# Two gated attention layers with ternary-weight feed-forward blocks over eight batches

A Trainium2 kernel in Tile, and a series of changes to it. Each change is traced through the code, then its result is given.

The kernel runs eight batches of 256 rows through two layers, each with an attention part and a gated feed-forward part whose weights are quantized to three values on chip. Queries and keys are split into a high and a low part, stashed in DRAM scratch tiles and loaded back as stacked operands for the score matmuls. `timeline` interleaves the steps of many jobs by position, so key and value work, weight quantization, attention heads and feed-forward chunks of different batches overlap. Tags with one to four slots in SBUF pools, and eight PSUM banks shared by `ps` with `ps0` and later `ps1`, hold the working tiles. The scheduler orders every engine and DMA from the recorded reads and writes of each tile.

## The inputs

The reference program's inputs, by name, type and shape:

~~~text
x: float32 [8, 256, 512]
ctx_2048: float32 [8, 256, 512]
g_xattn: float32 [2]
g_ffn: float32 [2]
L0_ffn_w_gate_up: float32 [4096, 512]
L0_ffn_w_proj: float32 [512, 2048]
L1_xattn_q_w: float32 [512, 512]
L1_xattn_q_b: float32 [512]
L1_xattn_k_w: float32 [512, 512]
L1_xattn_k_b: float32 [512]
L1_xattn_v_w: float32 [512, 512]
L1_xattn_v_b: float32 [512]
L1_xattn_k_img_w: float32 [512, 512]
L1_xattn_k_img_b: float32 [512]
L1_xattn_v_img_w: float32 [512, 512]
L1_xattn_v_img_b: float32 [512]
L1_xattn_o_w: float32 [512, 512]
L1_xattn_o_b: float32 [512]
L1_xattn_norm_q_w: float32 [512]
L1_xattn_norm_k_w: float32 [512]
L1_xattn_norm_k_img_w: float32 [512]
L1_ffn_w_norm: float32 [512]
L1_ffn_w_gv: float32 [4096, 512]
L1_ffn_w_out: float32 [512, 2048]
~~~

## The kernel

This version passes the check below.

~~~python
from contextlib import ExitStack
import concourse.bass as bass
import concourse.tile as tile
from concourse import mybir
from concourse.masks import make_causal_mask, make_identity
from concourse._compat import with_exitstack
F32 = mybir.dt.float32
F32R = mybir.dt.float32r
F16 = mybir.dt.float16
BF = mybir.dt.bfloat16
F8 = mybir.dt.float8e4
U8 = mybir.dt.uint8
U16 = mybir.dt.uint16
AF = mybir.ActivationFunctionType
ALU = mybir.AluOpType
AX = mybir.AxisListType
PSUM = bass.MemoryType.PSUM
DRAM = bass.MemoryType.DRAM
P = 128
B, S, D = 8, 256, 512
NT = B * S // P
NH, HD = 16, 32
DC = D // P
HID = 4 * D
HC = HID // P
GROUP = 64
LN_EPS = 1e-5
MAGIC = 12582912.0
MIN_SCALE = 172 * 2.0**-34
QW = 1024
UP0 = 2.0**10
H0 = 2.0**-21
CAUSAL = [(0, 0), (1, 0), (1, 1)]
FULL = [(0, 0), (0, 1), (1, 0), (1, 1)]
@with_exitstack
def flamingo_kernel(
    ctx: ExitStack,
    tc: tile.TileContext,
    x: bass.AP,
    cx: bass.AP,
    cxT: bass.AP,
    g_xattn: bass.AP,
    g_ffn: bass.AP,
    guT: bass.AP,
    projT: bass.AP,
    q_wT: bass.AP,
    k_wT: bass.AP,
    v_wT: bass.AP,
    o_wT: bass.AP,
    q_b: bass.AP,
    k_b: bass.AP,
    v_b: bass.AP,
    o_b: bass.AP,
    nq_w: bass.AP,
    nk_w: bass.AP,
    n_w: bass.AP,
    gvT: bass.AP,
    outT: bass.AP,
    out: bass.AP,
):
    nc = tc.nc
    xf = x.rearrange("b s d -> (b s) d")
    of = out.rearrange("b s d -> (b s) d")
    const = ctx.enter_context(tc.tile_pool(name="const", bufs=1))
    small = ctx.enter_context(tc.tile_pool(name="small", bufs=4))
    resid = ctx.enter_context(tc.tile_pool(name="resid", bufs=1))
    att = ctx.enter_context(tc.tile_pool(name="att", bufs=2))
    dram = ctx.enter_context(tc.tile_pool(name="dram", bufs=1, space=DRAM))
    ps = ctx.enter_context(tc.tile_pool(name="ps", bufs=1, space=PSUM))
    BANKS = {"s": 3, "o": 1}
    part_ps = {}
    def bank(tag, shape=(P, 512), dtype=F32, name=None):
        pool, n = (ps, BANKS[tag]) if tag in BANKS else part_ps[tag]
        return pool.tile(list(shape), dtype, tag=tag, name=name or tag, bufs=n)
    def banks(stack, name, **tags):
        pool = stack.enter_context(
            tc.tile_pool(name=name, bufs=1, space=PSUM, reuse_waits="tile")
        )
        part_ps.clear()
        part_ps.update({tag: (pool, n) for tag, n in tags.items()})
    xs = {}
    def load_x(b, pool):
        for i in (2 * b, 2 * b + 1):
            xs[i] = pool.tile([P, D], F32, tag=f"x{i}", name=f"x{i}")
            nc.sync.dma_start(out=xs[i], in_=xf[i * P : (i + 1) * P, :])
    gates = const.tile([P, 4], F32, name="gates")
    nc.scalar.dma_start(out=gates[:, 0:2], in_=g_xattn.partition_broadcast(P))
    nc.scalar.dma_start(out=gates[:, 2:4], in_=g_ffn.partition_broadcast(P))
    tg = const.tile([P, 4], F32, name="tg")
    nc.scalar.activation(tg, gates, AF.Tanh)
    tg_h0 = const.tile([P, 1], F32, name="tg_h0")
    nc.vector.tensor_scalar_mul(tg_h0, tg[:, 2:3], H0)
    ident = const.tile([P, P], F32, name="ident")
    make_identity(nc, ident)
    ident_b = const.tile([P, P], BF, name="ident_b")
    make_identity(nc, ident_b)
    mask_b = const.tile([P, P], BF, name="mask_b")
    make_causal_mask(nc, mask_b, mask_val=-1e30)
    ones = const.tile([P, P], F32, name="ones")
    nc.gpsimd.memset(ones, 1.0)
    junk = const.tile([P, D], BF, name="junk")
    mhalf = const.tile([P, 4], F32, name="mhalf")
    nc.gpsimd.memset(mhalf, -0.5)
    blk = const.tile([P, P], BF, name="blk")
    nc.vector.memset(blk, 0.0)
    nc.vector.memset(blk[0:GROUP, 0:GROUP], 1.0 / GROUP)
    nc.vector.memset(blk[GROUP:P, GROUP:P], 1.0 / GROUP)
    def rsqrt(src, n, mult, add):
        t = small.tile([P, 4], F32, tag="rs_t", name="rs_t")
        nc.vector.tensor_scalar(t[:, :n], src, mult, add, ALU.mult, ALU.add)
        r = small.tile([P, 4], F32, tag="rs_r", name="rs_r")
        nc.gpsimd.tensor_tensor(r[:, :n], t[:, :n], mhalf[:, :n], ALU.pow)
        return r
    def moments(tiles):
        mv = small.tile([P, 2, 2], F32, tag="ln_mv", name="ln_mv")
        for i, t in enumerate(tiles):
            st = small.tile([P, 6], F32, tag="ln_st", name="ln_st")
            nc.vector.bn_stats(st, t)
            nc.vector.bn_aggr(mv[:, i, :], st)
        return mv
    def layernorm(tiles, pool, tag, square=1.0, by_pool=False):
        n = len(tiles)
        mv = moments(tiles)
        if by_pool:
            nc.vector.tensor_scalar_mul(mv[:, :n, 0], mv[:, :n, 0], -1.0)
        r = rsqrt(mv[:, :n, 1], n, square, square * LN_EPS)
        ys = []
        for i, t in enumerate(tiles):
            y = pool.tile([P, D], F32, tag=tag, name=tag)
            eng, op = (nc.gpsimd, ALU.add) if by_pool else (nc.vector, ALU.subtract)
            eng.tensor_scalar(y, t, mv[:, i, 0:1], r[:, i : i + 1], op, ALU.mult)
            ys.append(y)
        return ys
    def transposed(tag, src):
        pt = bank(tag, (P, DC, P), name="turned")
        for c in range(DC):
            nc.tensor.transpose(pt[:, c, :], src[:, c * P : (c + 1) * P], ident)
        return pt
    def scratch(name):
        return dram.tile([4, 2, HD, DC * S], F32, name=name)
    def parts(qc, cols, src):
        nc.scalar.copy(qc[:, 0, :, cols], src)
        nc.vector.tensor_tensor(
            qc[:, 1, :, cols], src, qc[:, 0, :, cols].bitcast(F32), ALU.subtract
        )
    def new_parts():
        return att.tile([P, 2, DC, S], F32R, tag="qc", name="qc", bufs=1)
    def stash(qc, dst):
        for k in range(2):
            nc.sync.dma_start(
                out=dst[:, k], in_=qc[:, k].rearrange("p g t -> p (g t)").bitcast(F32)
            )
    def stack(src, r, is_key):
        tag = "ks" if is_key else "qs"
        t = att.tile([P, DC, S], F32R, tag=tag, name=tag, bufs=2)
        tf = t.rearrange("p g t -> p (g t)").bitcast(F32)
        if is_key:
            for k in range(2):
                nc.sync.dma_start(
                    out=tf[64 * k : 64 * (k + 1)],
                    in_=src[r, k].unsqueeze(0).broadcast_to([2, HD, DC * S]),
                )
        else:
            nc.sync.dma_start(
                out=tf,
                in_=src[r].rearrange("k d f -> (k d) f").unsqueeze(0).broadcast_to([2, 64, DC * S]),
            )
        return t
    def new_values(pool, ones_too=True):
        v = pool.tile([P, 2, NH, 3, HD + 1], BF, tag="v", name="v")
        if ones_too:
            nc.gpsimd.memset(v[:, :, :, 1:3, HD : HD + 1], 0.0)
            nc.gpsimd.memset(v[:, :, :, 0, HD : HD + 1], 1.0)
        return v
    def value_parts(v, kb, src, pool, tag):
        def heads(t):
            return t.rearrange("p (h d) -> p h d", d=HD)
        part = [v[:, kb, :, k, 0:HD] for k in range(3)]
        nc.scalar.copy(part[0], heads(src))
        rest = pool.tile([P, D], F32, tag=tag, name="rest", bufs=2)
        nc.gpsimd.tensor_tensor(heads(rest), heads(src), part[0], ALU.subtract)
        nc.scalar.copy(part[1], heads(rest))
        nc.gpsimd.tensor_tensor(part[2], heads(rest), part[1], ALU.subtract)
    class Attention:
        def __init__(self, b, blocks, name, by_pool=()):
            self.by_pool = by_pool
            self.b, self.blocks = b, blocks
            self.causal = len(blocks) == 3
            self.qd = scratch(f"qd{name}_{b}")
            self.st, self.p, self.pT = {}, {}, {}
            self.o = None
        def stacks(self, r):
            self.st[r] = stack(self.qd, r, False), stack(self.kd, r, True)
        def scores(self, n):
            r, g = n // DC, n % DC
            if g == 0:
                if r == 0:
                    self.og = att.tile([P, 4, DC, 2, HD + 1], F32, tag="og", name="og", bufs=2)
                self.st.pop(r - 1, None)
                if r + 1 < 4:
                    self.stacks(r + 1)
            qs, ks = self.st[r]
            s = bank("s", (P, 2, S))
            for qb in range(2):
                nc.tensor.matmul(
                    s[:, qb, :],
                    lhsT=qs[:, g, qb * P : (qb + 1) * P],
                    rhs=ks[:, g, :],
                    start=True,
                    stop=not self.causal,
                )
                if self.causal:
                    nc.tensor.matmul(
                        s[:, qb, qb * P : (qb + 1) * P],
                        lhsT=ident_b,
                        rhs=mask_b,
                        start=False,
                        stop=True,
                    )
            nm = small.tile([P, 2], F32, tag="nm", name="nm")
            p = att.tile([P, len(self.blocks) * P], F32, tag="p", name="p", bufs=3)
            if self.causal:
                for qb in range(2):
                    nc.vector.tensor_reduce(
                        nm[:, qb : qb + 1], s[:, qb, 0 : (qb + 1) * P], AX.X, ALU.max, negate=True
                    )
            else:
                nc.vector.tensor_reduce(nm, s, AX.X, ALU.max, negate=True)
            at = 0
            for qb in range(2):
                w = P * (qb + 1) if self.causal else S
                nc.scalar.activation(
                    p[:, at : at + w], s[:, qb, 0:w], AF.Exp, bias=nm[:, qb : qb + 1]
                )
                at += w
            self.p[n] = s, p
        def turn(self, n):
            (s, p), k = self.p.pop(n), len(self.blocks)
            pt = s.rearrange("p q (k c) -> p (q k) c", c=P)[:, 0:k]
            for i in range(k):
                nc.tensor.transpose(pt[:, i, :], p[:, i * P : (i + 1) * P], ident)
            pT = att.tile([P, 2, k, P], F16, tag="pT", name="pT", bufs=3)
            nc.scalar.activation(pT[:, 0], pt, AF.Copy, scale=2.0**15)
            if n in self.by_pool:
                scaled = p.rearrange("p (k c) -> p k c", c=P)
                nc.scalar.activation(scaled, pt, AF.Copy, scale=2.0**15)
                nc.gpsimd.tensor_tensor(pT[:, 1], scaled, pT[:, 0], ALU.subtract)
            else:
                nc.vector.scalar_tensor_tensor(
                    pT[:, 1], pt, 2.0**15, pT[:, 0], ALU.mult, ALU.subtract
                )
            self.pT[n] = pT
        def weigh(self, n):
            pT, r, g = self.pT.pop(n), n // DC, n % DC
            if g % 2 == 0:
                self.o = bank("o", (P, 2, 2, 3, HD + 1))
            for qb in range(2):
                mine = [i for i, block in enumerate(self.blocks) if block[0] == qb]
                for i in mine:
                    for k in range(2):
                        nc.tensor.matmul(
                            self.o[:, g % 2, qb],
                            lhsT=pT[:, k, i, :],
                            rhs=self.v[:, self.blocks[i][1], 4 * g + r],
                            start=(i == mine[0] and k == 0),
                            stop=(i == mine[-1] and k == 1),
                        )
            if g % 2 == 1:
                nc.vector.tensor_reduce(
                    self.og[:, r, g - 1 : g + 1].rearrange("p g q c -> p (g q) c"),
                    self.o.rearrange("p g q k c -> p (g q) c k"),
                    AX.X,
                    ALU.add,
                )
        def head(self, n):
            if n < NH:
                self.scores(n)
            if 1 <= n <= NH:
                self.turn(n - 1)
            if 2 <= n:
                self.weigh(n - 2)
        def heads(self):
            return [lambda n=n: self.head(n) for n in range(NH + 2)]
        def attended(self, gate=None):
            w = small.tile([P, 4, DC, 2], F32, tag="w", name="w", bufs=2)
            nc.vector.reciprocal(w, self.og[:, :, :, :, HD])
            if gate is not None:
                nc.vector.tensor_scalar_mul(w, w, gate)
            ts = []
            for qb in range(2):
                t = att.tile([P, D], F32, tag="ao", name="ao", bufs=2)
                nc.gpsimd.tensor_tensor(
                    t.rearrange("p (g r d) -> p r g d", g=DC, r=4),
                    self.og[:, :, :, qb, 0:HD],
                    w[:, :, :, qb].unsqueeze(3).broadcast_to([P, 4, DC, HD]),
                    ALU.mult,
                )
                ts.append(t)
            self.t = ts
    class Attention0(Attention):
        def __init__(self, b):
            super().__init__(b, CAUSAL, "0")
            self.kd = kd0[b]
        def ready(self):
            def values():
                self.v = new_values(att)
                c = att.tile([P, 2, D], F32, tag="c", name="c", bufs=1)
                nc.sync.dma_start(out=c, in_=cx[self.b].rearrange("(k p) d -> p k d", p=P))
                for kb in range(2):
                    value_parts(self.v, kb, c[:, kb, :], att, "ao")
            def norm():
                rows = [xs[2 * self.b], xs[2 * self.b + 1]]
                self.y = layernorm(rows, att, "y", float(HD))
            def keys():
                c = att.tile([P, DC, S], F32, tag="c", name="cT", bufs=1)
                nc.sync.dma_start(out=c, in_=cxT[self.b].rearrange("(c p) s -> p c s", p=P))
                qc = new_parts()
                parts(qc, slice(0, S), c)
                stash(qc, self.kd)
            def turn(i):
                if i == 0:
                    self.qc = new_parts()
                parts(self.qc, slice(i * P, (i + 1) * P), transposed("s", self.y[i]))
                if i == 1:
                    stash(self.qc, self.qd)
            return [keys, norm, values, lambda: turn(0), lambda: turn(1)]
        def done(self):
            def add():
                for i, t in enumerate(self.t):
                    xt = xs[2 * self.b + i]
                    nc.gpsimd.tensor_tensor(xt, xt, t, ALU.add)
            return [lambda: self.attended(tg[:, 0:1]), add]
    def linear(tag, srcT, i, w):
        pl = bank(tag, name="lin")
        for c in range(DC):
            nc.tensor.matmul(
                pl,
                lhsT=srcT[:, c, i * P : (i + 1) * P],
                rhs=w(c),
                start=(c == 0),
                stop=(c == DC - 1),
            )
        return pl
    def normed(src, w, bias, nw, dst, pool, lin, tag, to="y1", by_pool=False):
        ts, st = [], {}
        def first(i):
            if i == 0:
                st["ss"] = small.tile([P, 2], F32, tag="ss", name="ss")
            t = pool.tile([P, D], F32, tag=lin, name="lin", bufs=2)
            nc.vector.tensor_tensor(t, linear(to, src(), i, w), bias(), ALU.add)
            nc.scalar.activation(junk, t, AF.Square, accum_out=st["ss"][:, i : i + 1])
            ts.append(t)
        def scale():
            r = rsqrt(st["ss"], 2, 1.0 / D, 1e-6)
            for i, t in enumerate(ts):
                if by_pool:
                    nc.gpsimd.tensor_scalar(t, t, r[:, i : i + 1], 0.0, ALU.mult, ALU.add)
                    nc.gpsimd.tensor_tensor(t, t, nw(), ALU.mult)
                else:
                    nc.vector.scalar_tensor_tensor(t, t, r[:, i : i + 1], nw(), ALU.mult, ALU.mult)
        def turn(i):
            if i == 0:
                st["qc"] = new_parts()
            parts(st["qc"], slice(i * P, (i + 1) * P), transposed(tag, ts[i]))
            if i == 1:
                stash(st["qc"], dst)
        return [lambda: first(0), lambda: first(1), scale, lambda: turn(0), lambda: turn(1)]
    def load_w(pool, name, wT):
        w = pool.tile([P, DC, D], F32, tag=f"w{name}", name=f"w{name}")
        nc.sync.dma_start(out=w, in_=wT.rearrange("(c p) o -> p c o", p=P))
        return lambda c: w[:, c, :]
    def load_row(pool, name, row):
        t = pool.tile([P, D], F32, tag=f"r{name}", name=f"r{name}")
        nc.scalar.dma_start(out=t, in_=row.partition_broadcast(P))
        return t
    def timeline(*jobs):
        steps = [
            (a + (z - a) * (n + 0.5) / len(job), j, step)
            for j, (a, z, job) in enumerate(jobs)
            for n, step in enumerate(job)
        ]
        for _, _, step in sorted(steps, key=lambda e: e[:2]):
            step()
    kd0 = [scratch(f"kd0_{b}") for b in range(B)]
    kd1 = [scratch(f"kd1_{b}") for b in range(B)]
    vd1 = [dram.tile([P, 2 * NH * 3 * (HD + 1)], BF, name=f"vd1_{b}") for b in range(B)]
    gvq = [[dram.tile([P, HID], U8, name=f"gvq{c}{k}") for k in range(2)] for c in range(DC)]
    outq = [dram.tile([P, 4 * D], U8, name=f"outq{c}") for c in range(4)]
    w0ctx = ExitStack()
    banks(w0ctx, "ps0", gu=2, y0=1, y1=1)
    w0p = w0ctx.enter_context(tc.tile_pool(name="w0", bufs=1))
    wgu = [w0p.tile([P, 2 * HID], BF, tag=f"gu{c}", name=f"gu{c}") for c in range(DC)]
    wpr = [w0p.tile([P, 2 * D], F32R, tag=f"pr{c}", name=f"pr{c}") for c in range(HC // 2)]
    units0 = [
        (guT[c * P : (c + 1) * P, j : j + QW], wgu[c][:, j : j + QW])
        for k in range(HID // QW)
        for c in range(DC)
        for j in (k * QW, HID + k * QW)
    ] + [
        (projT[2 * c * P : 2 * (c + 1) * P, :].rearrange("(a p) d -> p a d", p=P), wpr[c])
        for c in range(HC // 2)
    ]
    def quantize0(src, dst, work):
        w = work.tile([P, QW], BF, tag="w", name="w", bufs=3)
        wv = w if len(src.shape) == 2 else w.rearrange("p (a d) -> p a d", d=D)
        nc.gpsimd.dma_start(out=wv, in_=src)
        a = work.tile([P, QW], BF, tag="wa", name="wa", bufs=2)
        nc.scalar.activation(a, w, AF.Abs)
        s = work.tile([P, QW], BF, tag="ws", name="ws", bufs=2)
        for k in range(QW // 512):
            cols = slice(k * 512, (k + 1) * 512)
            mean = bank("gu", name="mean")
            nc.tensor.matmul(mean, lhsT=blk, rhs=a[:, cols], start=True, stop=True)
            nc.scalar.copy(s[:, cols], mean)
        nc.vector.tensor_scalar_max(s, s, MIN_SCALE)
        nc.vector.tensor_tensor(s, s, a, ALU.subtract)
        m = work.tile([P, QW], BF, tag="wm", name="wm", bufs=2)
        nc.vector.tensor_tensor(m, s, a, ALU.is_lt)
        nc.vector.tensor_tensor(s, a, s, ALU.add)
        nc.scalar.activation(w, w, AF.Sign)
        nc.gpsimd.tensor_tensor(m, m, w, ALU.mult)
        nc.vector.tensor_tensor(dst, s, m, ALU.mult)
    att0 = {}
    with tc.tile_pool(name="p1", bufs=1, side="right") as p1:
        def keys_values(b):
            st = {}
            def load():
                cT = p1.tile([P, DC, S], F32, tag="cT", name="cT", bufs=2)
                nc.sync.dma_start(out=cT, in_=cxT[b].rearrange("(c p) s -> p c s", p=P))
                st["cT"] = cT
            def values(kb):
                if kb == 0:
                    st["v"] = new_values(p1)
                t = p1.tile([P, D], F32, tag="lin", name="lin", bufs=2)
                nc.vector.tensor_tensor(t, linear("y1", st["cT"], kb, wv), rvb, ALU.add)
                value_parts(st["v"], kb, t, p1, "lin")
                if kb == 1:
                    nc.sync.dma_start(out=vd1[b], in_=st["v"].rearrange("p k h j c -> p (k h j c)"))
            keys = normed(lambda: st["cT"], lambda c: wk(c), lambda: rkb, lambda: rnk, kd1[b], p1, "lin", "y0")
            return [load, *keys, lambda: values(0), lambda: values(1)]
        kv = [step for b in range(B) for step in keys_values(b)]
        kv.pop(0)()
        wk, wv = load_w(p1, "k", k_wT), load_w(p1, "v", v_wT)
        for b in range(2):
            load_x(b, resid)
        rkb, rvb, rnk = load_row(p1, "kb", k_b), load_row(p1, "vb", v_b), load_row(p1, "nk", nk_w)
        for b in range(B):
            att0[b] = Attention0(b)
        quants = [lambda u=u: quantize0(*u, p1) for u in units0]
        a = att0[0]
        a, z = att0[0], att0[1]
        timeline(
            (0.0, 1.0, kv),
            (0.0, 1.0, quants),
            (0.05, 0.2, a.ready()),
            (0.25, 0.26, [lambda: a.stacks(0)]),
            (0.3, 0.7, a.heads()),
            (0.72, 0.76, a.done()),
            (0.4, 0.6, z.ready()),
            (0.7, 0.71, [lambda: z.stacks(0)]),
            (0.75, 1.0, z.heads()[:7]),
        )
    resid2 = ctx.enter_context(tc.tile_pool(name="resid2", bufs=1, side="right", reuse_waits="tile"))
    mid = ctx.enter_context(tc.tile_pool(name="mid", bufs=1, side="right", reuse_waits="tile"))
    for b in range(2, B):
        load_x(b, resid2)
    class Feed0:
        def __init__(self, b):
            self.b = b
        def ready(self):
            def norm():
                rows = [xs[2 * self.b], xs[2 * self.b + 1]]
                self.y = layernorm(rows, att, "y", UP0**-2)
            def turn():
                self.xT = work.tile([P, 2, DC, S], F16, tag="xT", name="xT", bufs=2)
                for i, y in enumerate(self.y):
                    hi, lo = (self.xT[:, k, :, i * P : (i + 1) * P] for k in range(2))
                    pt = transposed("gu", y)
                    nc.scalar.copy(hi, pt)
                    nc.vector.tensor_tensor(lo, pt, hi, ALU.subtract)
            return [norm, turn]
        def hidden(self, c):
            if c == 0:
                self.acc = work.tile([P, S], F32, tag="acc", name="acc", bufs=2)
                self.ys = [bank("y0"), bank("y1")]
            gu = bank("gu", (P, 2, S))
            for k in range(2):
                j = k * HID + c * P
                for dc in range(DC):
                    for part in range(2):
                        nc.tensor.matmul(
                            gu[:, k, :],
                            lhsT=wgu[dc][:, j : j + P],
                            rhs=self.xT[:, part, dc, :],
                            start=(dc == 0 and part == 0),
                            stop=(dc == DC - 1 and part == 1),
                        )
            t = work.tile([P, S], F32, tag="t", name="t", bufs=2)
            nc.scalar.activation(t, gu[:, 0, :], AF.Tanh, scale=0.5 / UP0)
            nc.vector.scalar_tensor_tensor(t, t, 1.0, gu[:, 0, :], ALU.add, ALU.mult)
            h = work.tile([P, S], F32, tag="h", name="h", bufs=2)
            nc.vector.tensor_tensor(h, t, gu[:, 1, :], ALU.mult)
            hs = work.tile([P, 2, S], F32R, tag="hs", name="hs", bufs=3)
            nc.scalar.copy(hs[:, 0, :], h)
            nc.gpsimd.tensor_tensor(hs[:, 1, :], h, hs[:, 0, :].bitcast(F32), ALU.subtract)
            sq = self.acc if c == 0 else work.tile([P, S], F32, tag="sq", name="sq", bufs=2)
            nc.scalar.activation(sq, h, AF.Square, scale=H0)
            if c > 0:
                nc.gpsimd.tensor_tensor(self.acc, self.acc, sq, ALU.add)
            return hs
        def project(self, c, hs):
            for i in range(2):
                for part in range(2):
                    nc.tensor.matmul(
                        self.ys[i],
                        lhsT=hs[:, part, i * P : (i + 1) * P],
                        rhs=wpr[c // 2][:, (c % 2) * D : (c % 2 + 1) * D],
                        start=(c == 0 and part == 0),
                        stop=(c == HC - 1 and part == 1),
                    )
        def chunk(self, c):
            last = self.hs if c > 0 else None
            if c < HC:
                self.hs = self.hidden(c)
            if last is not None:
                self.project(c - 1, last)
            if c == HC:
                self.done()
        def chunks(self):
            return [lambda c=c: self.chunk(c) for c in range(HC + 1)]
        def done(self):
            ssq = bank("gu", (P, 2), name="ssq")
            for i in range(2):
                nc.tensor.matmul(
                    ssq[:, i : i + 1],
                    lhsT=self.acc[:, i * P : (i + 1) * P],
                    rhs=ones[:, 0:1],
                    start=True,
                    stop=True,
                )
            r = rsqrt(ssq, 2, 1.0 / HID, 2.0**-23)
            rg = small.tile([P, 2], F32, tag="rgf", name="rgf")
            nc.vector.tensor_scalar_mul(rg, r[:, 0:2], tg_h0)
            for i in range(2):
                xt = xs[2 * self.b + i]
                nc.vector.scalar_tensor_tensor(xt, self.ys[i], rg[:, i : i + 1], xt, ALU.mult, ALU.add)
    units1 = [
        (gvT[c * P : (c + 1) * P, j : j + QW], gvq[c][j // HID][:, j % HID : j % HID + QW], 0)
        for c in range(DC)
        for j in range(0, 2 * HID, QW)
    ] + [
        (
            outT[2 * c * P : 2 * (c + 1) * P, :].rearrange("(a p) d -> p a d", p=P),
            outq[c // 2][:, (c % 2) * QW : (c % 2 + 1) * QW],
            1,
        )
        for c in range(HC // 2)
    ]
    l1sum = const.tile([P, len(units1)], F32, name="l1sum")
    winv = const.tile([P, 2], F32, name="winv")
    wscale = const.tile([P, 2], F32, name="wscale")
    def load1(u):
        src = units1[u][0]
        w = mid.tile([P, QW], F32, tag="w1", name="w1", bufs=2)
        wv = w if len(src.shape) == 2 else w.rearrange("p (a d) -> p a d", d=D)
        nc.sync.dma_start(out=wv, in_=src)
        return w
    def measure1(u):
        w = load1(u)
        junk = mid.tile([P, QW], BF, tag="q1", name="junk1", bufs=1)
        nc.scalar.activation(junk, w, AF.Abs, accum_out=l1sum[:, u : u + 1])
    def scales1():
        n = 2 * HID * DC // QW
        sums = small.tile([P, 2], F32, tag="wsum", name="wsum")
        nc.vector.tensor_reduce(sums[:, 0:1], l1sum[:, 0:n], AX.X, ALU.add)
        nc.vector.tensor_reduce(sums[:, 1:2], l1sum[:, n:], AX.X, ALU.add)
        total = bank("gu", (P, 2), name="total")
        nc.tensor.matmul(total, lhsT=ones, rhs=sums, start=True, stop=True)
        for k, m in enumerate((2 * HID * D, HID * D)):
            nc.vector.tensor_scalar(
                winv[:, k : k + 1], total[:, k : k + 1], 1.0 / m, 1e-5, ALU.mult, ALU.max
            )
        nc.vector.reciprocal(wscale, winv)
    def quantize1(u):
        w = load1(u)
        _, dst, k = units1[u]
        nc.gpsimd.tensor_scalar(w, w, wscale[:, k : k + 1], MAGIC, ALU.mult, ALU.add)
        q = mid.tile([P, QW], BF, tag="q1", name="q1", bufs=1)
        nc.gpsimd.tensor_scalar(q, w, 1.0, -MAGIC, ALU.mult, ALU.add)
        q8 = mid.tile([P, QW], F8, tag="q8", name="q8", bufs=2)
        nc.vector.tensor_scalar(q8, q, 1.0, -1.0, ALU.min, ALU.max, saturate=False)
        nc.sync.dma_start(out=dst, in_=q8.bitcast(U8))
    class Attention1(Attention):
        def __init__(self, b):
            super().__init__(b, FULL, "1", range(1, NH, 2))
            self.kd = kd1[b]
        def turned(self, src):
            dT = att.tile([P, DC, S], F32, tag="c", name="xT1", bufs=1)
            for i, t in enumerate(src):
                nc.scalar.copy(dT[:, :, i * P : (i + 1) * P], transposed("s", t))
            return dT
        def ready(self):
            def norm():
                rows = [xs[2 * self.b], xs[2 * self.b + 1]]
                self.y = layernorm(rows, att, "y", by_pool=True)
            def turn():
                self.xT = self.turned(self.y)
            def values():
                self.v = new_values(att, False)
                nc.sync.dma_start(out=self.v.rearrange("p k h j c -> p (k h j c)"), in_=vd1[self.b])
            return [norm, turn, *normed(lambda: self.xT, lambda c: wq(c), lambda: rqb, lambda: rnq, self.qd, att, "ao", "s", "s" if self.b == 0 else "y1", True), values]
        def done(self):
            def turn():
                self.oT = self.turned(self.t)
            def add(i):
                xt = xs[2 * self.b + i]
                nc.gpsimd.tensor_tensor(xt, xt, rob, ALU.add)
                pl = linear("y1", self.oT, i, wo)
                nc.vector.scalar_tensor_tensor(xt, pl, tg[:, 1:2], xt, ALU.mult, ALU.add)
            return [self.attended, turn, lambda: add(0), lambda: add(1)]
    n1 = len(units1)
    wq = rqb = rnq = None
    att1 = [Attention1(b) for b in range(B)]
    with tc.tile_pool(name="f0", bufs=2, side="right", reuse_waits="tile") as work:
        feed0 = [Feed0(b) for b in range(B)]
        def open_queries():
            nonlocal wq, rqb, rnq
            halves = [mid.tile([P, 2, D], F32, tag="w1", name=f"wq{k}", bufs=2) for k in range(2)]
            for k in range(2):
                nc.sync.dma_start(
                    out=halves[k],
                    in_=q_wT[2 * k * P : 2 * (k + 1) * P, :].rearrange("(c p) o -> p c o", p=P),
                )
            wq = lambda c: halves[c // 2][:, c % 2, :]
            rqb = mid.tile([P, D], F32, tag="q1", name="rqb", bufs=1)
            nc.sync.dma_start(out=rqb, in_=q_b.partition_broadcast(P))
            rnq = load_row(mid, "nq", nq_w)
            nc.vector.tensor_scalar_mul(rnq, rnq, HD**-0.5)
        jobs = [
            (0.0, 2.5, [lambda u=u: measure1(u) for u in range(n1)]),
            (2.5, 2.6, [scales1]),
            (2.6, 6.0, [lambda u=u: quantize1(u) for u in range(n1)]),
            (5.9, 6.0, [open_queries]),
            (6.1, 6.5, att1[0].ready()),
            (6.55, 6.56, [lambda: att1[0].stacks(0)]),
            (6.7, 7.5, att1[0].heads()),
        ]
        for b in range(B):
            jobs.append((b, b + 1, feed0[b].chunks()))
            if b + 1 < B:
                heads = att0[b + 1].heads()
                jobs += [
                    (b - 0.4, b + 0.4, heads) if b else (0.0, 0.4, heads[7:]),
                    (b + 0.42, b + 0.5, att0[b + 1].done()),
                    (b + 0.6, b + 0.61, feed0[b + 1].ready()[:1]),
                    (b + 0.9, b + 0.91, feed0[b + 1].ready()[1:]),
                ]
            if b + 2 < B:
                jobs += [
                    (b + 0.05, b + 0.3, att0[b + 2].ready()),
                    (b + 0.45, b + 0.46, [lambda b=b: att0[b + 2].stacks(0)]),
                ]
        for step in feed0[0].ready():
            step()
        timeline(*jobs)
    w0ctx.close()
    banks(ctx, "ps1", gu=2, y0=1, y1=1)
    w1p = ctx.enter_context(tc.tile_pool(name="w1", bufs=1, reuse_waits="tile"))
    wo = load_w(w1p, "o", o_wT)
    rob = load_row(w1p, "ob", o_b)
    nc.vector.tensor_scalar_mul(rob, rob, tg[:, 1:2])
    nw = load_row(w1p, "nw", n_w)
    wgv = [[w1p.tile([P, HID], F8, tag=f"gv{c}{k}", name=f"gv{c}{k}") for k in range(2)] for c in range(DC)]
    wout = [w1p.tile([P, 4, D], F8, tag=f"ou{c}", name=f"ou{c}") for c in range(4)]
    for c in range(DC):
        for k in range(2):
            nc.scalar.dma_start(out=wgv[c][k].bitcast(U8), in_=gvq[c][k])
    for c in range(4):
        nc.scalar.dma_start(out=wout[c].rearrange("p a d -> p (a d)").bitcast(U8), in_=outq[c])
    work = ctx.enter_context(tc.tile_pool(name="f1", bufs=2, side="right", reuse_waits="tile"))
    wide = ctx.enter_context(tc.tile_pool(name="f1w", bufs=2, reuse_waits="tile"))
    def rounded(dst, src, sc):
        n = src.shape[-1]
        for k in range(0, n, 1024):
            cols = slice(k, min(n, k + 1024))
            nc.vector.tensor_scalar(src[:, cols], src[:, cols], sc, MAGIC, ALU.mult, ALU.add)
            nc.gpsimd.tensor_scalar(dst[:, cols], src[:, cols], 1.0, -MAGIC, ALU.mult, ALU.add)
    def scale8(amax):
        inv = small.tile([P, 1], F32, tag="s8i", name="s8i")
        nc.vector.tensor_scalar(inv, amax, 1e-5, 1.0 / 127.0, ALU.max, ALU.mult)
        sc = small.tile([P, 1], F32, tag="s8", name="s8")
        nc.vector.reciprocal(sc, inv)
        return sc, inv
    class Feed1:
        def __init__(self, i):
            self.i = i
        def ready(self):
            def norm():
                xt = xs[self.i]
                mv = moments([xt])
                m, var = mv[:, 0, 0:1], mv[:, 0, 1:2]
                r = rsqrt(var, 1, 1.0, LN_EPS)[:, 0:1]
                nc.vector.tensor_scalar_mul(m, m, -1.0)
                y = work.tile([P, D], F32, tag="yr", name="yr", bufs=2)
                nc.gpsimd.tensor_scalar(y, xt, m, r, ALU.add, ALU.mult)
                v2 = small.tile([P, 1], F32, tag="v2", name="v2")
                nc.vector.scalar_tensor_tensor(v2, r, r, var, ALU.mult, ALU.mult)
                r2 = rsqrt(v2, 1, 1.0, 1e-5)[:, 0:1]
                z = work.tile([P, D], F32, tag="z", name="z", bufs=2)
                nc.gpsimd.tensor_tensor(z, y, nw, ALU.mult)
                amax = small.tile([P, 1], F32, tag="amax", name="amax")
                nc.vector.tensor_reduce(amax, z, AX.X, ALU.max, apply_absolute_value=True)
                nc.vector.tensor_tensor(amax, amax, r2, ALU.mult)
                sc, inv = scale8(amax)
                nc.vector.tensor_tensor(sc, sc, r2, ALU.mult)
                self.zq = work.tile([P, D], BF, tag="zq", name="zq", bufs=2)
                rounded(self.zq, z, sc)
                nc.gpsimd.tensor_scalar(y, y, tg[:, 3:4], 0.0, ALU.mult, ALU.add)
                nc.gpsimd.tensor_tensor(xt, xt, y, ALU.add)
                self.back = small.tile([P, 3], F32, tag="back", name="back")
                back = self.back
                nc.vector.tensor_tensor(back[:, 0:1], inv, winv[:, 0:1], ALU.mult)
                nc.vector.tensor_scalar_mul(back[:, 1:2], back[:, 0:1], 0.5)
                nc.vector.tensor_tensor(back[:, 2:3], back[:, 0:1], back[:, 1:2], ALU.mult)
            def turn():
                pt = bank("gu", (P, DC, P), BF, name="zt")
                for c in range(DC):
                    nc.tensor.transpose(pt[:, c, :], self.zq[:, c * P : (c + 1) * P], ident_b)
                self.zT = work.tile([P, DC, P], BF, tag="zT", name="zT", bufs=2)
                nc.vector.tensor_copy(self.zT, pt)
            return [norm, turn]
        def glu(self, k):
            if k == 0:
                self.u = wide.tile([P, HID], F32, tag="u", name="u", bufs=2)
                self.amax = small.tile([P, HID // S], F32, tag="umax", name="umax")
            gu = bank("gu", (P, 2, S))
            for half in range(2):
                for c in range(DC):
                    nc.tensor.matmul(
                        gu[:, half, :],
                        lhsT=self.zT[:, c, :],
                        rhs=wgv[c][1 - half][:, k * S : (k + 1) * S],
                        start=(c == 0),
                        stop=(c == DC - 1),
                    )
            t = work.tile([P, S], F32, tag="t1", name="t1", bufs=2)
            nc.scalar.activation(t, gu[:, 0, :], AF.Tanh, scale=self.back[:, 1:2])
            nc.vector.scalar_tensor_tensor(t, t, 1.0, gu[:, 0, :], ALU.add, ALU.mult)
            cols = self.u[:, k * S : (k + 1) * S]
            nc.vector.tensor_tensor(cols, t, gu[:, 1, :], ALU.mult)
            nc.vector.tensor_reduce(
                self.amax[:, k : k + 1], cols, AX.X, ALU.max, apply_absolute_value=True
            )
        def glus(self):
            return [lambda k=k: self.glu(k) for k in range(HID // S)]
        def done(self):
            def quantize():
                amax = small.tile([P, 1], F32, tag="amax", name="amax")
                nc.vector.tensor_reduce(amax, self.amax, AX.X, ALU.max)
                nc.vector.tensor_tensor(amax, amax, self.back[:, 2:3], ALU.mult)
                sc, self.inv = scale8(amax)
                nc.vector.tensor_tensor(sc, sc, self.back[:, 2:3], ALU.mult)
                self.uq = wide.tile([P, HID], BF, tag="uq", name="uq", bufs=1)
                rounded(self.uq, self.u, sc)
            def turn(k):
                if k == 0:
                    self.uT = work.tile([P, HC, P], BF, tag="uT", name="uT", bufs=1)
                pt = bank("gu", (P, 8, P), BF, name="ut")
                for c in range(8):
                    nc.tensor.transpose(
                        pt[:, c, :], self.uq[:, (8 * k + c) * P : (8 * k + c + 1) * P], ident_b
                    )
                nc.scalar.copy(self.uT[:, 8 * k : 8 * (k + 1), :], pt)
            def project():
                py = bank("y0", name="py")
                for c in range(HC):
                    nc.tensor.matmul(
                        py,
                        lhsT=self.uT[:, c, :],
                        rhs=wout[c // 4][:, c % 4, :],
                        start=(c == 0),
                        stop=(c == HC - 1),
                    )
                g = small.tile([P, 1], F32, tag="g3", name="g3")
                nc.vector.tensor_scalar(g, self.inv, winv[:, 1:2], tg[:, 3:4], ALU.mult, ALU.mult)
                xt, i = xs[self.i], self.i
                nc.vector.scalar_tensor_tensor(xt, py, g, xt, ALU.mult, ALU.add)
                nc.sync.dma_start(out=of[i * P : (i + 1) * P, :], in_=xt)
            return [quantize, lambda: turn(0), lambda: turn(1), project]
    feed1 = [Feed1(i) for i in range(NT)]
    jobs = []
    for b in range(B):
        first, second = feed1[2 * b], feed1[2 * b + 1]
        if b + 1 < B:
            jobs.append((b, b + 0.85, att1[b + 1].heads()))
        if b + 2 < B:
            jobs.append((b + 0.25, b + 0.7, att1[b + 2].ready()))
            jobs.append((b + 0.8, b + 0.82, [lambda b=b: att1[b + 2].stacks(0)]))
        done = att1[b].done()
        jobs += [
            (b - 0.14, b - 0.13, done[:1]),
            (b, b + 0.12, done[1:]),
            (b + 0.13, b + 0.14, first.ready()[:1]),
            (b + 0.29, b + 0.3, first.ready()[1:]),
            (b + 0.3, b + 0.8, first.glus()),
            (b + 0.45, b + 0.46, second.ready()[:1]),
            (b + 0.7, b + 0.71, second.ready()[1:]),
            (b + 0.8, b + 1.3, second.glus()),
            (b + 0.81, b + 0.82, first.done()[:1]),
            (b + 0.95, b + 1.05, first.done()[1:]),
            (b + 1.31, b + 1.32, second.done()[:1]),
            (b + 1.45, b + 1.55, second.done()[1:]),
        ]
    for step in att1[1].ready() + [lambda: att1[1].stacks(0)]:
        step()
    timeline(*jobs)
_PLAIN = {
    "x": "x",
    "cx": "ctx_2048",
    "g_xattn": "g_xattn",
    "g_ffn": "g_ffn",
    "q_b": "L1_xattn_q_b",
    "k_b": "L1_xattn_k_img_b",
    "v_b": "L1_xattn_v_img_b",
    "o_b": "L1_xattn_o_b",
    "nq_w": "L1_xattn_norm_q_w",
    "nk_w": "L1_xattn_norm_k_img_w",
    "n_w": "L1_ffn_w_norm",
}
_TURNED = {
    "cxT": "ctx_2048",
    "guT": "L0_ffn_w_gate_up",
    "projT": "L0_ffn_w_proj",
    "q_wT": "L1_xattn_q_w",
    "k_wT": "L1_xattn_k_img_w",
    "v_wT": "L1_xattn_v_img_w",
    "o_wT": "L1_xattn_o_w",
    "gvT": "L1_ffn_w_gv",
    "outT": "L1_ffn_w_out",
}
def kernel(**inputs):
    import numpy as _np
    import concourse.bacc as _bacc
    import concourse.tile as _tile
    from concourse import mybir as _mybir
    from concourse.bass_utils import run_bass_kernel_spmd as _run
    nc = _bacc.Bacc("TRN2", target_bir_lowering=False, num_devices=1)
    arrays, args = {}, {}
    for name, of in (_PLAIN | _TURNED).items():
        a = _np.asarray(inputs[of])
        if name in _TURNED:
            a = _np.swapaxes(a, -1, -2)
        a = _np.ascontiguousarray(a)
        arrays[f"in_{name}_dram"] = a
        args[name] = nc.dram_tensor(
            f"in_{name}_dram", a.shape, _mybir.dt.from_np(a.dtype), kind="ExternalInput"
        ).ap()
    args["out"] = nc.dram_tensor("out_0_dram", (B, S, D), F32, kind="ExternalOutput").ap()
    with _tile.TileContext(nc, schedule_with_timeline_sim=True) as tc:
        flamingo_kernel(tc, **args)
    r = _run(nc, [arrays], core_ids=[0])
    return r.results[0]["out_0_dram"]
~~~

## The check

Each version is built for the chip and then run in the instruction-level simulator with its race detector on. The run must end, and the outputs must be finite and agree with the reference within bounds. A version can fail by a data race (a PSUM bank conflict among them), a semaphore race, a deadlock, NaN or inf, wrong values, a read of memory that it has not written, or a refusal by the build. The simulator fills memory that was never written with NaN and refuses most reads of bytes that still belong to an earlier tile. Tile gives a tile its slot at its first write; tiles of one tag take their slots in the order in which the code first writes them, while other ready work may be reordered; a deadlock over slots is found when the kernel is built.

## Change 1, to the kernel above

~~~diff
--- before.py
+++ after.py
@@ -73,9 +73,7 @@
         pool, n = (ps, BANKS[tag]) if tag in BANKS else part_ps[tag]
         return pool.tile(list(shape), dtype, tag=tag, name=name or tag, bufs=n)
     def banks(stack, name, **tags):
-        pool = stack.enter_context(
-            tc.tile_pool(name=name, bufs=1, space=PSUM, reuse_waits="tile")
-        )
+        pool = stack.enter_context(tc.tile_pool(name=name, bufs=1, space=PSUM))
         part_ps.clear()
         part_ps.update({tag: (pool, n) for tag, n in tags.items()})
     xs = {}
~~~

The change drops `reuse_waits="tile"` from the PSUM pools that `banks` opens, so `ps0` and `ps1` take the default reuse behaviour. Two things are to be checked: whether the first writes to `ps1` tiles wait for every access of the `ps0` tiles that held the same banks, and whether those waits can all be met in the order in which the code around `w0ctx.close()` is issued.

`ps` holds 3 banks for `s` and 1 for `o`, and `ps0` and `ps1` each hold 2 for `gu` and 1 each for `y0` and `y1`. `w0ctx.close()` stands before `banks(ctx, "ps1", gu=2, y0=1, y1=1)`, so at most 4 + 4 = 8 banks are open at any time. `part_ps.clear()` and the update after it make every later `bank` call for `gu`, `y0` or `y1` take `ps1`. A tile's release depends on all its accessors, so a first write to a `ps1` tile follows the reads and writes of the `ps0` tiles in its bank.

The last `ps0` users are the steps of `feed0[7]`: `project(15)`, then `done`, whose two `scalar_tensor_tensor` calls read `self.ys`. They run inside `timeline(*jobs)`, which returns only after every step is called. `att1[0].ready()` passes `"s"` for both of its PSUM tags, its `heads` take `s` and `o`, and its `done`, which takes `y1`, belongs to the last timeline. No `ps0` accessor is issued after the close, and none reads a `ps1` result. Even a wait for the whole of `ps0` points only backwards in the code, so no circle can form.

Verdict: it passes the check.

Result: the version passed the check.

## Change 2, to the kernel above

~~~diff
--- before.py
+++ after.py
@@ -401,11 +401,11 @@
         for c in range(HC // 2)
     ]
     def quantize0(src, dst, work):
-        w = work.tile([P, QW], BF, tag="w", name="w", bufs=3)
+        w = work.tile([P, QW], BF, tag="w", name="w", bufs=2)
         wv = w if len(src.shape) == 2 else w.rearrange("p (a d) -> p a d", d=D)
         nc.gpsimd.dma_start(out=wv, in_=src)
         a = work.tile([P, QW], BF, tag="wa", name="wa", bufs=2)
-        nc.scalar.activation(a, w, AF.Abs)
+        nc.vector.tensor_scalar(a.bitcast(U16), w.bitcast(U16), 0x7FFF, None, ALU.bitwise_and)
         s = work.tile([P, QW], BF, tag="ws", name="ws", bufs=2)
         for k in range(QW // 512):
             cols = slice(k * 512, (k + 1) * 512)
~~~

The change gives tag `w` in `quantize0` two slots instead of three and computes `a` with a VectorE bitwise AND on `U16` views instead of a ScalarE `Abs`. Two things are to be checked: whether each `w` slot is refilled only after the last read of its previous tile, and whether the masked `U16` write leaves `a` holding the bf16 magnitude of `w` for every later reader.

`units0` has 2 × 4 × 2 + 8 = 24 entries, so 24 `w` tiles pass through 2 slots. Each is written by `nc.gpsimd.dma_start(out=wv, in_=src)`, where `wv` is the tile or a view of it. It is read by the AND, rewritten in place by `nc.scalar.activation(w, w, AF.Sign)`, and last read by `nc.gpsimd.tensor_tensor(m, m, w, ALU.mult)`. All four come from one call. The DMA of unit u + 2 waits for the product of unit u, and unit u needs nothing from a later unit, so the slots pass on. `Sign` writes `w` only after the AND has read it.

The Trainium skill's page "DVE: scalar operands, raw-bit mode, write accounting and state across instructions" says that AND is exact on raw bits, that a uint16 stream is zero-extended and its low 16 bits are written back, and that an immediate is a raw pattern. `0x7FFF` clears bit 15, the bf16 sign, and keeps the other 15 bits. All 1024 elements of `a` are written. The two matmuls, the subtract, `is_lt` and the add read those bytes as bf16 and wait on that tile's write, so each sees the magnitude.

Verdict: it passes the check.

Result: the version passed the check.

## Change 3, on top of change 2

~~~diff
--- before.py
+++ after.py
@@ -83,6 +83,8 @@
         for i in (2 * b, 2 * b + 1):
             xs[i] = pool.tile([P, D], F32, tag=f"x{i}", name=f"x{i}")
             nc.sync.dma_start(out=xs[i], in_=xf[i * P : (i + 1) * P, :])
+    for b in range(3):
+        load_x(b, resid)
     gates = const.tile([P, 4], F32, name="gates")
     nc.scalar.dma_start(out=gates[:, 0:2], in_=g_xattn.partition_broadcast(P))
     nc.scalar.dma_start(out=gates[:, 2:4], in_=g_ffn.partition_broadcast(P))
@@ -98,7 +100,6 @@
     make_causal_mask(nc, mask_b, mask_val=-1e30)
     ones = const.tile([P, P], F32, name="ones")
     nc.gpsimd.memset(ones, 1.0)
-    junk = const.tile([P, D], BF, name="junk")
     mhalf = const.tile([P, 4], F32, name="mhalf")
     nc.gpsimd.memset(mhalf, -0.5)
     blk = const.tile([P, P], BF, name="blk")
@@ -138,9 +139,9 @@
         return pt
     def scratch(name):
         return dram.tile([4, 2, HD, DC * S], F32, name=name)
-    def parts(qc, cols, src):
+    def parts(qc, cols, src, lo=None):
         nc.scalar.copy(qc[:, 0, :, cols], src)
-        nc.vector.tensor_tensor(
+        (lo or nc.vector).tensor_tensor(
             qc[:, 1, :, cols], src, qc[:, 0, :, cols].bitcast(F32), ALU.subtract
         )
     def new_parts():
@@ -311,19 +312,13 @@
             def norm():
                 rows = [xs[2 * self.b], xs[2 * self.b + 1]]
                 self.y = layernorm(rows, att, "y", float(HD))
-            def keys():
-                c = att.tile([P, DC, S], F32, tag="c", name="cT", bufs=1)
-                nc.sync.dma_start(out=c, in_=cxT[self.b].rearrange("(c p) s -> p c s", p=P))
-                qc = new_parts()
-                parts(qc, slice(0, S), c)
-                stash(qc, self.kd)
             def turn(i):
                 if i == 0:
                     self.qc = new_parts()
                 parts(self.qc, slice(i * P, (i + 1) * P), transposed("s", self.y[i]))
                 if i == 1:
                     stash(self.qc, self.qd)
-            return [keys, norm, values, lambda: turn(0), lambda: turn(1)]
+            return [norm, values, lambda: turn(0), lambda: turn(1)]
         def done(self):
             def add():
                 for i, t in enumerate(self.t):
@@ -348,6 +343,7 @@
                 st["ss"] = small.tile([P, 2], F32, tag="ss", name="ss")
             t = pool.tile([P, D], F32, tag=lin, name="lin", bufs=2)
             nc.vector.tensor_tensor(t, linear(to, src(), i, w), bias(), ALU.add)
+            junk = pool.tile([P, D], BF, tag="junk", name="junk", bufs=1)
             nc.scalar.activation(junk, t, AF.Square, accum_out=st["ss"][:, i : i + 1])
             ts.append(t)
         def scale():
@@ -405,7 +401,7 @@
         wv = w if len(src.shape) == 2 else w.rearrange("p (a d) -> p a d", d=D)
         nc.gpsimd.dma_start(out=wv, in_=src)
         a = work.tile([P, QW], BF, tag="wa", name="wa", bufs=2)
-        nc.vector.tensor_scalar(a.bitcast(U16), w.bitcast(U16), 0x7FFF, None, ALU.bitwise_and)
+        nc.scalar.activation(a, w, AF.Abs)
         s = work.tile([P, QW], BF, tag="ws", name="ws", bufs=2)
         for k in range(QW // 512):
             cols = slice(k * 512, (k + 1) * 512)
@@ -422,11 +418,16 @@
         nc.vector.tensor_tensor(dst, s, m, ALU.mult)
     att0 = {}
     with tc.tile_pool(name="p1", bufs=1, side="right") as p1:
+        wk, wv = load_w(p1, "k", k_wT), load_w(p1, "v", v_wT)
+        rkb, rvb, rnk = load_row(p1, "kb", k_b), load_row(p1, "vb", v_b), load_row(p1, "nk", nk_w)
         def keys_values(b):
             st = {}
             def load():
                 cT = p1.tile([P, DC, S], F32, tag="cT", name="cT", bufs=2)
                 nc.sync.dma_start(out=cT, in_=cxT[b].rearrange("(c p) s -> p c s", p=P))
+                qc = new_parts()
+                parts(qc, slice(0, S), cT, nc.gpsimd)
+                stash(qc, kd0[b])
                 st["cT"] = cT
             def values(kb):
                 if kb == 0:
~~~

The change loads three batches of `x` into `resid` early, moves the layer-0 key split into `load`, makes `junk` a per-pool tile, restores `AF.Abs`, and adds earlier weight and row loads beside the existing ones. Two things are to be checked: whether the pools open together still fit in SBUF, and whether tiles loaded twice under one tag leave every reader with the live tile.

`load_x` now runs for b = 0, 1, 2 into `resid`: tags `x0` to `x5`, 2 KiB each per partition, 12 KiB. The kept line `for b in range(2, B):` still puts `x4` to `x15` into `resid2`: 12 tiles, 24 KiB. When `f0` opens, `p1` is closed, but `const` (2.0 KiB), `small` (2.1), `att` (69.6, with its new `junk`), `w0` (32 + 32 = 64) and `mid` (8 + 2 + 2 + 2 = 14) are open. `f0` wants 8 for `xT`, 6 for `hs` and 2 each for `acc`, `t`, `h` and `sq`: 22. The sum is 2.0 + 2.1 + 12 + 69.6 + 64 + 24 + 14 + 22 = 209.7 KiB. The Trainium skill's page "SBUF — State Buffer" leaves about 208. `p1` itself fitted earlier, at 149.8 + 57.2 = 207.0.

The tiles loaded twice do no harm. Their first copies have a DMA writer and no reader, so the one slot passes on. `xs[i]` is rebound, and `lambda c: wk(c)`, `lambda: rkb` and `values` look their names up when called, after the second load. The space for `f0` alone stops the build.

Verdict: the build refuses it.

Result: the version was refused by the build.

~~~text
ValueError: Not enough space for pool "f0" with 22 kb per partition, max_allocated=0 in MemoryType.SB. There was 20.0625 kb per partition left
  Pool allocated at kernel.py:625
  line 861, in kernel: flamingo_kernel(tc, **args)
~~~

## Change 4, to the kernel above

~~~diff
--- before.py
+++ after.py
@@ -323,7 +323,7 @@
                 parts(self.qc, slice(i * P, (i + 1) * P), transposed("s", self.y[i]))
                 if i == 1:
                     stash(self.qc, self.qd)
-            return [keys, norm, values, lambda: turn(0), lambda: turn(1)]
+            return [norm, values, lambda: turn(0), lambda: turn(1)]
         def done(self):
             def add():
                 for i, t in enumerate(self.t):
@@ -348,6 +348,7 @@
                 st["ss"] = small.tile([P, 2], F32, tag="ss", name="ss")
             t = pool.tile([P, D], F32, tag=lin, name="lin", bufs=2)
             nc.vector.tensor_tensor(t, linear(to, src(), i, w), bias(), ALU.add)
+            junk = pool.tile([P, D], BF, tag="junk", name="junk", bufs=1)
             nc.scalar.activation(junk, t, AF.Square, accum_out=st["ss"][:, i : i + 1])
             ts.append(t)
         def scale():
~~~

The change takes `keys` out of the list that `Attention0.ready` returns and allocates `junk` inside `normed` from the caller's pool. Two things are to be checked: whether the pools open together still fit in SBUF with the added `junk` tiles, and whether every `kd0[b]` is written before `stacks` reads it through `self.kd`.

`normed` now takes a 1 KiB `junk` tile from its caller: `p1` for the keys and `att` for the later queries, while the `const` one stays. When `p1` opens, `const` (3.0 KiB), `small` (2.1), `resid` (8), `att` (69.6) and `w0` (64) make 146.8, and `p1` adds 59.2: 206.0 of 208. Later `resid2`, `mid` and `f0` add 24 + 14 + 22 = 60: 206.8. The pools fit.

`self.kd = kd0[b]` is written by one line only, `stash(qc, self.kd)` inside `keys`. The other stashes go to `self.qd` or to `dst`, which is `kd1[b]` or again `self.qd`. With `keys` out of the returned list, nothing calls it, so no instruction writes any `kd0[b]`.

`a.stacks(0)`, at position 0.255 of the first timeline, then calls `stack(self.qd, r, False), stack(self.kd, r, True)`. The key branch issues two DMAs that copy `src[0, 0]` and `src[0, 1]` of `kd0[0]` into the halves of `ks`. There is no earlier write to wait for, and never-written memory holds NaN in the simulator. On a chip the leftover HBM bytes would enter the scores instead, which is wrong there too.

Verdict: it produces NaN or inf.

Result: the version produced NaN or inf.

~~~text
NonfiniteError: kd0_0_103 has 65536 nan elements, 100%
~~~

## Change 5, on top of change 2

~~~diff
--- before.py
+++ after.py
@@ -83,6 +83,8 @@
         for i in (2 * b, 2 * b + 1):
             xs[i] = pool.tile([P, D], F32, tag=f"x{i}", name=f"x{i}")
             nc.sync.dma_start(out=xs[i], in_=xf[i * P : (i + 1) * P, :])
+    for b in range(3):
+        load_x(b, resid)
     gates = const.tile([P, 4], F32, name="gates")
     nc.scalar.dma_start(out=gates[:, 0:2], in_=g_xattn.partition_broadcast(P))
     nc.scalar.dma_start(out=gates[:, 2:4], in_=g_ffn.partition_broadcast(P))
@@ -98,7 +100,6 @@
     make_causal_mask(nc, mask_b, mask_val=-1e30)
     ones = const.tile([P, P], F32, name="ones")
     nc.gpsimd.memset(ones, 1.0)
-    junk = const.tile([P, D], BF, name="junk")
     mhalf = const.tile([P, 4], F32, name="mhalf")
     nc.gpsimd.memset(mhalf, -0.5)
     blk = const.tile([P, P], BF, name="blk")
@@ -138,9 +139,9 @@
         return pt
     def scratch(name):
         return dram.tile([4, 2, HD, DC * S], F32, name=name)
-    def parts(qc, cols, src):
+    def parts(qc, cols, src, lo=None):
         nc.scalar.copy(qc[:, 0, :, cols], src)
-        nc.vector.tensor_tensor(
+        (lo or nc.vector).tensor_tensor(
             qc[:, 1, :, cols], src, qc[:, 0, :, cols].bitcast(F32), ALU.subtract
         )
     def new_parts():
@@ -311,19 +312,13 @@
             def norm():
                 rows = [xs[2 * self.b], xs[2 * self.b + 1]]
                 self.y = layernorm(rows, att, "y", float(HD))
-            def keys():
-                c = att.tile([P, DC, S], F32, tag="c", name="cT", bufs=1)
-                nc.sync.dma_start(out=c, in_=cxT[self.b].rearrange("(c p) s -> p c s", p=P))
-                qc = new_parts()
-                parts(qc, slice(0, S), c)
-                stash(qc, self.kd)
             def turn(i):
                 if i == 0:
                     self.qc = new_parts()
                 parts(self.qc, slice(i * P, (i + 1) * P), transposed("s", self.y[i]))
                 if i == 1:
                     stash(self.qc, self.qd)
-            return [keys, norm, values, lambda: turn(0), lambda: turn(1)]
+            return [norm, values, lambda: turn(0), lambda: turn(1)]
         def done(self):
             def add():
                 for i, t in enumerate(self.t):
@@ -348,6 +343,7 @@
                 st["ss"] = small.tile([P, 2], F32, tag="ss", name="ss")
             t = pool.tile([P, D], F32, tag=lin, name="lin", bufs=2)
             nc.vector.tensor_tensor(t, linear(to, src(), i, w), bias(), ALU.add)
+            junk = pool.tile([P, D], BF, tag="junk", name="junk", bufs=1)
             nc.scalar.activation(junk, t, AF.Square, accum_out=st["ss"][:, i : i + 1])
             ts.append(t)
         def scale():
@@ -405,7 +401,7 @@
         wv = w if len(src.shape) == 2 else w.rearrange("p (a d) -> p a d", d=D)
         nc.gpsimd.dma_start(out=wv, in_=src)
         a = work.tile([P, QW], BF, tag="wa", name="wa", bufs=2)
-        nc.vector.tensor_scalar(a.bitcast(U16), w.bitcast(U16), 0x7FFF, None, ALU.bitwise_and)
+        nc.scalar.activation(a, w, AF.Abs)
         s = work.tile([P, QW], BF, tag="ws", name="ws", bufs=2)
         for k in range(QW // 512):
             cols = slice(k * 512, (k + 1) * 512)
@@ -422,11 +418,16 @@
         nc.vector.tensor_tensor(dst, s, m, ALU.mult)
     att0 = {}
     with tc.tile_pool(name="p1", bufs=1, side="right") as p1:
+        wk, wv = load_w(p1, "k", k_wT), load_w(p1, "v", v_wT)
+        rkb, rvb, rnk = load_row(p1, "kb", k_b), load_row(p1, "vb", v_b), load_row(p1, "nk", nk_w)
         def keys_values(b):
             st = {}
             def load():
                 cT = p1.tile([P, DC, S], F32, tag="cT", name="cT", bufs=2)
                 nc.sync.dma_start(out=cT, in_=cxT[b].rearrange("(c p) s -> p c s", p=P))
+                qc = new_parts()
+                parts(qc, slice(0, S), cT, nc.gpsimd)
+                stash(qc, kd0[b])
                 st["cT"] = cT
             def values(kb):
                 if kb == 0:
@@ -436,14 +437,9 @@
                 value_parts(st["v"], kb, t, p1, "lin")
                 if kb == 1:
                     nc.sync.dma_start(out=vd1[b], in_=st["v"].rearrange("p k h j c -> p (k h j c)"))
-            keys = normed(lambda: st["cT"], lambda c: wk(c), lambda: rkb, lambda: rnk, kd1[b], p1, "lin", "y0")
+            keys = normed(lambda: st["cT"], wk, lambda: rkb, lambda: rnk, kd1[b], p1, "lin", "y0")
             return [load, *keys, lambda: values(0), lambda: values(1)]
         kv = [step for b in range(B) for step in keys_values(b)]
-        kv.pop(0)()
-        wk, wv = load_w(p1, "k", k_wT), load_w(p1, "v", v_wT)
-        for b in range(2):
-            load_x(b, resid)
-        rkb, rvb, rnk = load_row(p1, "kb", k_b), load_row(p1, "vb", v_b), load_row(p1, "nk", nk_w)
         for b in range(B):
             att0[b] = Attention0(b)
         quants = [lambda u=u: quantize0(*u, p1) for u in units0]
@@ -462,7 +458,7 @@
         )
     resid2 = ctx.enter_context(tc.tile_pool(name="resid2", bufs=1, side="right", reuse_waits="tile"))
     mid = ctx.enter_context(tc.tile_pool(name="mid", bufs=1, side="right", reuse_waits="tile"))
-    for b in range(2, B):
+    for b in range(3, B):
         load_x(b, resid2)
     class Feed0:
         def __init__(self, b):
~~~

The change moves the layer-0 key split into `load`, hoists weight, row and three `x` batch loads, makes `junk` a per-pool tile, and restores `AF.Abs`. Two things are to be checked: whether the single `qc` slot can always pass on when `load` steps fall between `turn(0)` and `turn(1)`, and whether each `kd0[b]` is stashed before `stacks` for that batch reads it.

`kv` has 8 batches of 8 steps, so `load(b)` sits at (8b + 0.5)/64 and the turns of `normed` at (8b + 4.5)/64 and (8b + 5.5)/64. `a.ready()` puts `turn(0)` and `turn(1)` at 0.144 and 0.181, and `z.ready()` at 0.525 and 0.575. The loads nearest are at 0.133, 0.258, 0.508 and 0.633, outside both pairs, and each fills and stashes its own `qc` within one step.

One other step does fall inside: `turn(0)` of `normed` for batch 4, at 0.570. Its copy waits for `z`'s `qc`. `z`'s `turn(1)` needs `self.y[1]`, `ident`, an `s` bank and the `qc` that `z` already holds, while the waiting step holds `y0`. The copy, subtract and stash of `turn(1)` do not depend on that step, so they go ahead and free the slot.

`stash(qc, kd0[b])` fills all of `kd0[b]`: 128 rows of 1024 for each of the two parts. `load(0)` at 0.008 precedes `a.stacks(0)` at 0.255, and `load(1)` at 0.133 precedes `z.stacks(0)` at 0.705. Batches 2 to 7 call `stacks` in the timeline under `f0`, after all eight loads. The recorded write of the DRAM tile then holds each read back.

Verdict: it passes the check.

Result: the version passed the check.

## Change 6, on top of change 5

~~~diff
--- before.py
+++ after.py
@@ -73,9 +73,7 @@
         pool, n = (ps, BANKS[tag]) if tag in BANKS else part_ps[tag]
         return pool.tile(list(shape), dtype, tag=tag, name=name or tag, bufs=n)
     def banks(stack, name, **tags):
-        pool = stack.enter_context(
-            tc.tile_pool(name=name, bufs=1, space=PSUM, reuse_waits="tile")
-        )
+        pool = stack.enter_context(tc.tile_pool(name=name, bufs=1, space=PSUM))
         part_ps.clear()
         part_ps.update({tag: (pool, n) for tag, n in tags.items()})
     xs = {}
@@ -401,7 +399,7 @@
         wv = w if len(src.shape) == 2 else w.rearrange("p (a d) -> p a d", d=D)
         nc.gpsimd.dma_start(out=wv, in_=src)
         a = work.tile([P, QW], BF, tag="wa", name="wa", bufs=2)
-        nc.scalar.activation(a, w, AF.Abs)
+        nc.vector.tensor_scalar(a.bitcast(U16), w.bitcast(U16), 0x7FFF, None, ALU.bitwise_and)
         s = work.tile([P, QW], BF, tag="ws", name="ws", bufs=2)
         for k in range(QW // 512):
             cols = slice(k * 512, (k + 1) * 512)
@@ -409,9 +407,10 @@
             nc.tensor.matmul(mean, lhsT=blk, rhs=a[:, cols], start=True, stop=True)
             nc.scalar.copy(s[:, cols], mean)
         nc.vector.tensor_scalar_max(s, s, MIN_SCALE)
+        m = work.tile([P, QW], BF, tag="wm", name="wm", bufs=2)
+        nc.vector.tensor_scalar_mul(m, s, 0.5)
+        nc.vector.tensor_tensor(m, m, a, ALU.is_lt)
         nc.vector.tensor_tensor(s, s, a, ALU.subtract)
-        m = work.tile([P, QW], BF, tag="wm", name="wm", bufs=2)
-        nc.vector.tensor_tensor(m, s, a, ALU.is_lt)
         nc.vector.tensor_tensor(s, a, s, ALU.add)
         nc.scalar.activation(w, w, AF.Sign)
         nc.gpsimd.tensor_tensor(m, m, w, ALU.mult)
@@ -456,8 +455,8 @@
             (0.7, 0.71, [lambda: z.stacks(0)]),
             (0.75, 1.0, z.heads()[:7]),
         )
-    resid2 = ctx.enter_context(tc.tile_pool(name="resid2", bufs=1, side="right", reuse_waits="tile"))
-    mid = ctx.enter_context(tc.tile_pool(name="mid", bufs=1, side="right", reuse_waits="tile"))
+    resid2 = ctx.enter_context(tc.tile_pool(name="resid2", bufs=1, side="right"))
+    mid = ctx.enter_context(tc.tile_pool(name="mid", bufs=1, side="right"))
     for b in range(3, B):
         load_x(b, resid2)
     class Feed0:
@@ -617,7 +616,7 @@
     n1 = len(units1)
     wq = rqb = rnq = None
     att1 = [Attention1(b) for b in range(B)]
-    with tc.tile_pool(name="f0", bufs=2, side="right", reuse_waits="tile") as work:
+    with tc.tile_pool(name="f0", bufs=2, side="right") as work:
         feed0 = [Feed0(b) for b in range(B)]
         def open_queries():
             nonlocal wq, rqb, rnq
@@ -661,7 +660,7 @@
         timeline(*jobs)
     w0ctx.close()
     banks(ctx, "ps1", gu=2, y0=1, y1=1)
-    w1p = ctx.enter_context(tc.tile_pool(name="w1", bufs=1, reuse_waits="tile"))
+    w1p = ctx.enter_context(tc.tile_pool(name="w1", bufs=1))
     wo = load_w(w1p, "o", o_wT)
     rob = load_row(w1p, "ob", o_b)
     nc.vector.tensor_scalar_mul(rob, rob, tg[:, 1:2])
@@ -673,8 +672,8 @@
             nc.scalar.dma_start(out=wgv[c][k].bitcast(U8), in_=gvq[c][k])
     for c in range(4):
         nc.scalar.dma_start(out=wout[c].rearrange("p a d -> p (a d)").bitcast(U8), in_=outq[c])
-    work = ctx.enter_context(tc.tile_pool(name="f1", bufs=2, side="right", reuse_waits="tile"))
-    wide = ctx.enter_context(tc.tile_pool(name="f1w", bufs=2, reuse_waits="tile"))
+    work = ctx.enter_context(tc.tile_pool(name="f1", bufs=2, side="right"))
+    wide = ctx.enter_context(tc.tile_pool(name="f1w", bufs=2))
     def rounded(dst, src, sc):
         n = src.shape[-1]
         for k in range(0, n, 1024):
~~~

The change removes `reuse_waits="tile"` from every pool and, in `quantize0`, computes `a` by a `U16` mask and `m` by comparing half of `s` with `a`. Two things are to be checked: whether pools opened over closed ones wait for all earlier accesses without a cyclic wait, and whether the new `m` selects the same elements before `s` is overwritten.

`resid2`, `mid` and `f0` open where `p1` was, `w1` and `f1w` where `w0` was, `f1` after `f0`, and `ps1` after `ps0`. `p1` tiles are touched only by the weight and row loads and the steps of `kv` and `quants`, which all run inside its `with`. `z.heads()[:7]` leaves work for later, but on `att`, `small` and `ps` tiles. The `w0`, `f0` and `ps0` tiles are last used by steps of the timeline that returns before `w0ctx.close()`. Those steps read `xs`, `att` and `small` tiles filled by earlier code, and nothing from the pools opened next. A wait for a whole closed pool therefore points backwards, and no circle closes.

In `quantize0`, the `0x7FFF` mask clears the bf16 sign bit, so `a` is the magnitude of `w`. `s` is at least `MIN_SCALE`, about 1e-8, so halving it is exact, and `m` becomes s/2 < a. The version it starts from tested the rounded s − a against a. Between a/2 and 2a that difference is exact; below a/2 it is negative and above 2a it rounds to no less than a. Both select s < 2a. `nc.vector.tensor_scalar_mul(m, s, 0.5)` reads `s` before the subtract, and the recorded dependency keeps that order.

Verdict: it passes the check.

Result: the version passed the check.

## Change 7, on top of change 5

~~~diff
--- before.py
+++ after.py
@@ -397,7 +397,7 @@
         for c in range(HC // 2)
     ]
     def quantize0(src, dst, work):
-        w = work.tile([P, QW], BF, tag="w", name="w", bufs=2)
+        w = work.tile([P, QW], BF, tag="w", name="w", bufs=3)
         wv = w if len(src.shape) == 2 else w.rearrange("p (a d) -> p a d", d=D)
         nc.gpsimd.dma_start(out=wv, in_=src)
         a = work.tile([P, QW], BF, tag="wa", name="wa", bufs=2)
~~~

The change gives tag `w` in `quantize0` three slots instead of two. Two things are to be checked: whether each `w` slot is refilled by the GpSimd DMA only after the product of `m` and `w` has read its previous tile, and whether `p1` with the larger tag fits in SBUF beside `const`, `small`, `resid`, `att` and `w0`.

`units0` gives 24 units, so 24 `w` tiles pass through 3 slots. Each is filled by `nc.gpsimd.dma_start(out=wv, in_=src)`, rewritten by `Sign` and last read by `nc.gpsimd.tensor_tensor(m, m, w, ALU.mult)`. The DMA of unit u + 3 waits for the product of unit u, which needs no later tile. The refill order holds.

A slot takes a multiple of 32 bytes per partition. `const` needs 2080 bytes and `small` 2176, together 4.16 KiB. `resid` holds `x0` to `x5`: 12. `att` holds `qc`, `qs` and `ks` at 8 each, `v` 12.375, `og` 8.25, `p` and `pT` 6 each, `ao`, `c` and `y` 4 each, and `junk` 1: 69.63. `w0` is 64. These make 149.78 KiB.

`p1` needs 3 × 2 = 6 for `w`, 4 each for `wa`, `ws`, `wm` and `lin`, 8 for `cT`, 6.19 for `v`, 1 for `junk`, 16 for the two weights and 6 for three rows: 59.19. The total is 208.97 KiB. The Trainium skill's page "SBUF — State Buffer" gives 224 − 16, about 208. `p1` overruns the space by about 1 KiB, and the build cannot place it.

Verdict: the build refuses it.

Result: the version was refused by the build.

~~~text
ValueError: Not enough space for pool "p1" with 59.1875 kb per partition, max_allocated=0 in MemoryType.SB. There was 58.0625 kb per partition left
  Pool allocated at kernel.py:420
  line 856, in kernel: flamingo_kernel(tc, **args)
~~~
